# Two attention layers and a top-8 mixture of experts, four batches

A Trainium2 kernel in raw Bass, and a series of changes to it. Each change is traced through the code, then its result is given.

Each engine runs its own program, and semaphores with explicit counts order the sharing of buffers between engines. In `attend`, 144 blocks per batch pass through a pipeline: Vector adds a query part from `F` to key columns held in the four-slot ring `BR`, Scalar applies Tanh, and the tensor engine turns the result into scores in PSUM. Scalar then takes the exponential into `EB`, Vector masks the diagonal blocks, the tensor engine multiplies by the value ring `XR` into `ACC`, and Pool sums the exponentials into `DS`. The first attention of the next batch runs beside these blocks, and a gate followed by expert layers finishes the computation. Several semaphores start above zero through Pool's `sem_inc` lines, so that the first users of each buffer pass their waits.

## The inputs

The reference program's inputs, by name, type and shape:

~~~text
x: float32 [4, 128, 64, 64]
L0_conv_w1: float32 [64, 128]
L0_conv_b1: float32 [64]
L0_conv_a1: float32 []
L0_conv_w2: float32 [64, 128]
L0_conv_b2: float32 [64]
L0_conv_a2: float32 []
L0_conv_wa: float32 [128, 128]
L0_conv_ba: float32 [128]
L0_conv_aa: float32 []
L1_attn_W1: float32 [256, 16]
L1_attn_b1: float32 [16]
L1_attn_w2: float32 [16, 1]
L1_attn_b2: float32 [1]
L1_ffn_gate_w: float32 [64, 128]
L1_ffn_gate_b: float32 [64]
L1_ffn_weight1: float32 [64, 129, 512]
L1_ffn_weight2: float32 [64, 513, 128]
~~~

## The kernel

This version passes the check below. Parts that the changes do not touch are left out, as marked.

~~~python
import concourse.bass as bass
from concourse import mybir
from contextlib import ExitStack
BATCH, CH, TOK = 4, 128, 4096
HALF = CH // 2
CHUNK = 512
NCH = TOK // CHUNK
BLK = 128
NBLK = TOK // BLK
PER = CHUNK // BLK
AH = 16
KEYS = CH // AH
UNITS = 4
EXP, HID, OUT = 64, 512, 128
GRP = EXP // 4
PAIR = 2
PPC = NBLK // PAIR
PAIRS = NCH * PPC
SKIP = 2
GN_EPS, LN_EPS, DEN_EPS = 1e-5, 1e-5, 1e-10
_COLS = [("ident", 128), ("gmat", 128), ("tri", 128), ("w12", 128), ("wa", 128), ("gw", 64), ("w1a", 128),
         ("w1b", 8 * 128), ("w2k", 4 * 32), ("ba", 128), ("b12", 1), ("a12", 1), ("b1", 1), ("b2", 1),
# ... lines 23 to 27 left out
NPACK = _n
def blocks_before(c):
    return PER * c * (c + 1) // 2
NB = blocks_before(NCH)
class Block:
    def __init__(self, n, c, jb, diag, first, last):
        self.n, self.c, self.jb, self.diag, self.first, self.last = n, c, jb, diag, first, last
        self.off = 0 if diag is None else BLK * diag
        self.par = self.ring = None
def each_block(eng, emit):
    prev = None
    for c in range(NCH):
        n0, full = blocks_before(c), PER * c
        def blk(jb, ring, diag=None):
            x = Block(n0 + jb, c, jb, diag, isinstance(jb, int) and jb == 0, diag == PER - 1)
            x.par, x.ring = ring % 2, ring
            return x
        if full:
# ... lines 46 to 60 left out
def hybrid_kernel(nc, x, pack, sel, w1, w2, b1all, b2all, out, y2_dram, p_dram, eo_dram):
    f32, bf16 = mybir.dt.float32, mybir.dt.bfloat16
    ALU = mybir.AluOpType
    ACT = mybir.ActivationFunctionType
    AXX = mybir.AxisListType.X
    mm = nc.tensor.matmul
    ctx = ExitStack()
    with ctx:
        def sb(name, shape):
            return ctx.enter_context(nc.sbuf_tensor(name, shape, f32))
        def sem(name):
            return ctx.enter_context(nc.semaphore(name))
        PK = sb("packed", [128, NPACK])
        X = sb("residual", [128, TOK])
        XN = sb("normed_channels", [128, TOK])
        E1 = sb("e1_and_minus_max", [HALF + 1, TOK])
        E2 = sb("e2", [HALF, TOK])
        VT = sb("asm_tokens", [128, NBLK, 128])
        XT = sb("normed_tokens", [128, NBLK, 128])
        F = sb("query_part", [128, TOK])
        SA = sb("conv_prob_sums", [128, TOK])
        S = sb("tanh_slots", [128, UNITS, 4, CHUNK])
        PROB = sb("conv_probs", [128, 2, PAIR, CHUNK])
        E2R = sb("e2_and_ones_ring", [HALF + 1, 2, PAIR * BLK])
        VR = sb("asm_ring", [128, 2, PAIR * 128])
        EB = sb("exp_scores", [128, 2, CHUNK])
        DS = sb("exp_sums", [128, 2, CHUNK])
        ACCS = sb("context_copy", [128, CHUNK])
        RD = sb("recip_denominator", [128, CHUNK])
        B = sb("key_part", [128, TOK // KEYS])
        BR = sb("key_part_ring", [128, PER, CH // KEYS])
        XR = sb("value_ring", [128, PER, 128])
        ONES = sb("ones", [128, 128])
        MX = sb("row_max", [128, NBLK, 4])
        M1 = sb("row_max_all", [128, NBLK])
        NM = sb("rows", [NBLK, 128])
        ST = sb("stats", [128, NBLK, 6])
        MV = sb("mean_var", [128, NBLK, 2])
        RS = sb("rstd", [128, NBLK])
        SM = sb("small", [128, 16])
        TOP = sb("top8", [EXP, 8])
        PL = sb("pooled", [128, EXP, BATCH])
# ... lines 103 to 105 left out
        CA = XN[:, :]
# ... lines 107 to 110 left out
        PT = flat[:, 0:NBLK * EXP].rearrange("p (k e) -> p k e", e=EXP)
        LOG, REM, SELP = E1[0:EXP, :], E2[0:EXP, :], F[0:EXP, :]
        W1G = SA[:, :].rearrange("p (s e h) -> p s e h", s=2, e=4)
        W2G = XN[:, :].rearrange("p (s e c o) -> p s e c o", s=2, e=4, c=4)
        SELB = XC2[0:EXP, 2048:4096]
        B1A = PROB[0:EXP, 0, 0, :]
        B2A = PROB[0:EXP, 0, 1, 0:OUT]
        HS = X[:, 0:HID]
        HT = X[:, 1024:1536].rearrange("p (c m) -> p c m", c=4)
        ES = VT[:, 0:GRP, :]
        EO = XT[0:EXP, 0:BATCH, :]
        YF = [F[:, :], flat[:, 0:TOK]]
        PF = [E1[0:EXP, :], E2[0:EXP, :]]
        PS = ctx.enter_context(nc.psum_tensor("ps", [128, 8, 512], f32))
        ACC, DEN, PVB = PS[:, 4, :], PS[:, 5, :], PS[:, 6, :]
        def pk(k, rows=128):
            a, z = _AT[k]
            return PK[0:rows, a:z]
        w1b = pk("w1b").rearrange("p (r m) -> p r m", r=KEYS)
        w2k = pk("w2k").rearrange("p (k m) -> p k m", k=4)
        s_const = sem("consts_loaded")
        s_ones = sem("ones_set")
        s_x = sem("x_to_norm_loaded")
        s_xr = sem("x_residual_loaded")
        s_y2 = sem("y2_saved")
        s_p = sem("probs_saved")
        s_alone = sem("waits_alone")
        s_v = sem("vector_step")
        s_chst = sem("channel_stats_ready")
        s_chsq = sem("channel_squares_ready")
        s_gv = sem("group_variance_ready")
        s_gd = sem("group_stddev_ready")
        s_lv = sem("token_variance_ready")
        s_ld = sem("token_stddev_ready")
        s_xn = sem("gn_ready")
        s_wr = [sem(f"work_bank_ready{i}") for i in range(2)]
        s_wf = [sem(f"work_bank_free{i}") for i in range(2)]
        s_ea = sem("projections_ready")
        s_eh = sem("e_high_parts_ready")
        s_em = sem("e_middle_parts_ready")
        s_mxq = sem("max_scores_ready")
        s_mxd = sem("max_scores_used")
        s_m1 = sem("row_max_ready")
        s_nm = sem("minus_max_ready")
        s_nmr = sem("minus_max_row_loaded")
        s_cz = sem("conv_sums_cleared")
        s_cr = sem("conv_rings_ready")
        s_qk = sem("conv_scores_ready")
        s_pe = sem("conv_probs_ready")
        s_pv = sem("conv_probs_used")
        s_pt1 = sem("conv_pair_summed")
        s_ps = sem("conv_sums_added")
        s_ca = sem("conv_numerator_added")
        s_rr = sem("recip_rows_ready")
        s_rrl = sem("recip_row_loaded")
        s_cm = sem("conv_scaled")
        s_cx = sem("conv_residual_added")
        s_xt = sem("tokens_ready")
        s_kr = sem("query_and_key_parts_ready")
        s_br = sem("key_parts_copied")
        s_vr = sem("value_ring_ready")
        s_sum = sem("sums_ready")
        s_th = sem("tanh_ready")
        s_tu = sem("tanh_used")
        s_ex = sem("exp_ready")
        s_mk = sem("exp_masked")
        s_ep = sem("exp_used_by_product")
        s_es = sem("exp_used_by_sum")
        s_dc = sem("context_chunk_ready")
        s_da = sem("context_copied")
        s_dd = sem("denominator_used")
        s_dx = sem("context_added")
        s_lx = sem("gate_max_ready")
        s_le = sem("gate_exp_ready")
        s_sp = sem("selected_ready")
        s_pt = sem("selected_tokens_ready")
        s_pl = sem("pooled_ready")
        s_ec = sem("expert_consts_loaded")
        s_w = [sem(f"ffn_weights_loaded{i}") for i in range(2)]
        s_wu = sem("ffn_weights_used")
        s_h = sem("ffn_hidden_ready")
        s_g = sem("ffn_gelu_ready")
        s_ht = sem("ffn_hidden_transposed")
        s_htc = sem("ffn_hidden_copied")
        s_oc = sem("ffn_out_copied")
        s_eo = sem("expert_out_saved")
        s_eol = sem("expert_out_loaded")
        s_fl = [sem(f"final_inputs_loaded{i}") for i in range(2)]
        s_fm = sem("final_product_ready")
        s_fa = sem("final_added")
        s_out = [sem(f"out_saved{i}") for i in range(2)]
        SECTIONS = {
            "prep": [("gn", 2), ("e", 2 * NCH), ("max", 1)],
            "ln": [("t", NCH), ("c", NCH), ("f", NCH), ("b", 1)],
            "gate": [("t", NCH), ("c", NCH), ("l", NCH), ("p", 4), ("pl", 1)],
            "fin": [("den", 1), ("row", 1), ("bc", NCH)],
        }
        def uses(section, step, i):
            n = 0
# ... lines 210 to 221 left out
        def total(*sections):
            return [sum(TOTALS[k][p] for k in sections) for p in range(2)]
        TOTALS = {}
# ... lines 225 to 229 left out
        PRO, ITER = total("prep", "fin"), total("ln", "prep", "gate", "fin")
        def before(section, b, p):
            first = isinstance(b, int) and b == 0
            if section == "prep":
                return 0 if first else (b - 1) * ITER[p] + PRO[p] + total("ln")[p]
            if section == "fin":
                return total("prep")[p] if first else (b - 1) * ITER[p] + PRO[p] + total("ln", "prep", "gate")[p]
            n = b * ITER[p] + PRO[p]
            if section == "gate":
                last = isinstance(b, int) and b == BATCH - 1
                n = n + (total("ln") if last else total("ln", "prep"))[p]
            return n
        def bank(section, step, i=0):
            return PS[:, 6 + uses(section, step, i)[0], :]
        def used(section, step, i=0):
            return s_wf[uses(section, step, i)[0]]
        def written(section, step, i=0):
            return s_wr[uses(section, step, i)[0]]
        def bank_ready(eng, section, b, step, i=0):
            p, n = uses(section, step, i)
            eng.wait_ge(s_wr[p], before(section, b, p) + n + 1)
        def bank_free(eng, section, b, step, i=0, alone=False):
            p, n = uses(section, step, i)
            (wait_alone if alone else wait)(eng, s_wf[p], before(section, b, p) + n + 1)
        def bank_read(eng, section, b, step, i=0):
            p, n = uses(section, step, i)
            eng.wait_ge(s_wf[p], before(section, b, p) + n + 2)
        def wait(eng, sm, value):
            eng.wait_ge(sm, value)
        def wait_alone(eng, sm, value):
            eng.wait_ge(sm, value)
            eng.sem_inc(s_alone, 1)
# ... lines 262 to 274 left out
        def beside(cur):
            if cur is None or cur.c < SKIP or (cur.c == NCH - 1 and cur.diag is not None):
                return None
            return cur.n - blocks_before(SKIP)
        def alone_pairs(eng, emit):
            for u in range(PER):
                emit(u, u, u == 0)
            with eng.Fori(1, PAIRS // PER) as h:
                for u in range(PER):
                    emit(PER * h + u, u, False)
        def cols(p):
            if isinstance(p, int):
                return p // PPC * CHUNK, p % PPC * (PAIR * BLK)
            return (p // PPC) * CHUNK, (p % PPC) * (PAIR * BLK)
        block = ctx.enter_context(nc.Block())
        @block.sync
        def _(sp):
            sp.dma_start(PK[:, :], pack).then_inc(s_const, 16)
            def prep(b):
                if not isinstance(b, int):
                    wait_alone(sp, s_kr, b)
                sp.dma_start(XN[:, :], rows(x, b)).then_inc(s_x, 16)
                sp.wait_ge(s_nm, b + 1)
                sp.dma_start(E1[HALF:HALF + 1, :], NM[:, :]).then_inc(s_nmr, 16)
            def rows(dram, b):
                return dram[b] if isinstance(b, int) else dram[bass.ds(b, 1), :, :].rearrange("a c t -> (a c) t")
            def conv_alone():
                pass
            def finalize(b):
                if not isinstance(b, int):
                    wait_alone(sp, s_y2, 16 * b)
                    wait_alone(sp, s_lv, 2 * b)
                sp.dma_start(X[:, :], rows(x, b)).then_inc(s_xr, 16)
                sp.wait_ge(s_rr, b + 1)
                sp.dma_start(E1[HALF:HALF + 1, :], NM[:, :]).then_inc(s_rrl, 16)
            def norm(b):
                pass
            def attend(b, conv):
                wait_alone(sp, s_dx, (b + 1) * NCH)
                sp.dma_start(rows(y2_dram, b), X[:, :]).then_inc(s_y2, 16)
            def gate(b):
                wait_alone(sp, s_sp, b + 1)
                sp.dma_start(rows(p_dram, b), SELP).then_inc(s_p, 16)
# ... lines 318 to 322 left out
            sp.dma_start(B2A, b2all).then_inc(s_ec, 16)
            for g in range(GRP):
                if g >= 2:
                    sp.wait_ge(s_wu, g - 1)
                sp.dma_start(W1G[:, g % 2, :, :], w1[4 * g:4 * g + 4, 0:CH, :].rearrange("e d h -> d e h"))\
                    .then_inc(s_w[g % 2], 16)
                for q in range(4):
                    sp.dma_start(W2G[:, g % 2, q, :, :], w2[4 * g + q, 0:HID, :].rearrange("(c p) o -> p c o", p=128))\
                        .then_inc(s_w[g % 2], 16)
            sp.wait_ge(s_oc, GRP)
            eo_v = eo_dram.rearrange("b (g q) o -> q b g o", q=4)
            for q in range(4):
                sp.dma_start(eo_v[q], ES[32 * q:32 * q + BATCH, :, :]).then_inc(s_eo, 16)
            sp.wait_ge(s_p, BATCH * 16)
            for b in range(BATCH):
                i = b % 2
                if b >= 2:
                    sp.wait_ge(s_out[i], 16)
                sp.dma_start(YF[i], y2_dram[b]).then_inc(s_fl[i], 16)
                sp.dma_start(PF[i], p_dram[b]).then_inc(s_fl[i], 16)
                if b == 0:
                    sp.wait_ge(s_eo, 64)
                    sp.dma_start(EO, eo_dram.rearrange("b e o -> e b o")).then_inc(s_eol, 16)
                if b >= 1:
                    sp.wait_ge(s_fa, NCH * b)
                    sp.dma_start(out[b - 1], YF[1 - i]).then_inc(s_out[1 - i], 16)
            sp.wait_ge(s_fa, NCH * BATCH)
            sp.dma_start(out[BATCH - 1], YF[(BATCH - 1) % 2]).then_inc(s_out[(BATCH - 1) % 2], 16)
            sp.wait_ge(s_out[0], 32)
            sp.wait_ge(s_out[1], 32)
        @block.gpsimd
        def _(pool):
            pool.memset(ONES[:, :], 1.0).then_inc(s_ones, 1)
            pool.wait_ge(s_ones, 1)
            pool.memset(E2R[HALF:HALF + 1, :, :], 1.0).then_inc(s_ones, 1)
            pool.sem_inc(s_wf[0], 1)
            pool.sem_inc(s_wf[1], 1)
            pool.sem_inc(s_pv, 2)
            pool.sem_inc(s_ps, 2)
            for s_one in (s_pe, s_ca, s_da, s_dd, s_sum):
                pool.sem_inc(s_one, 1)
            pool.sem_inc(s_tu, UNITS)
            pool.sem_inc(s_ep, 4)
            pool.sem_inc(s_es, 2)
            def prep(b):
                wait_alone(pool, s_m1, b + 1)
                if not (isinstance(b, int) and b == 0):
                    wait_alone(pool, s_cx, b * NCH)
                pool.memset(CA, 0.0).then_inc(s_cz, 1)
                pool.memset(SA[:, :], 0.0).then_inc(s_cz, 1)
                pool.wait_ge(s_cz, 2 * b + 2)
            def rings(b, p, slot):
                wait_alone(pool, s_pv, b * PAIRS + p + 1)
                kc = cols(p)[1]
                pool.tensor_copy(E2R[0:HALF, slot % 2, :], E2[:, bass.ds(kc, PAIR * BLK)])
                pool.tensor_copy(VR[:, slot % 2, :], XC2[:, bass.ds(kc, PAIR * BLK)]).then_inc(s_cr, 1)
            def conv_sum(b, p, slot):
                pool.wait_ge(s_pe, b * PAIRS + p + 2)
                pool.wait_ge(s_ps, b * PAIRS + p + 2)
                pool.tensor_tensor(T2[:, :], PROB[:, slot % 2, 0, :], PROB[:, slot % 2, 1, :], ALU.add).then_inc(s_pt1, 1)
                pool.wait_ge(s_pt1, b * PAIRS + p + 1)
                sc = SA[:, bass.ds(cols(p)[0], CHUNK)]
                pool.tensor_tensor(sc, sc, T2[:, :], ALU.add).then_inc(s_ps, 1)
            def conv_alone():
                pool.wait_ge(s_ea, 1)
                def pair(p, slot, first):
                    rings(0, p, slot)
                    if not first:
                        conv_sum(0, p - 1, slot - 1)
                alone_pairs(pool, pair)
                conv_sum(0, PAIRS - 1, 3)
            def finalize(b):
                pass
            def norm(b):
                pass
            def attend(b, conv):
                pool.wait_ge(s_kr, b + 1)
                def step(cur, prev):
                    p = beside(cur) if conv else None
                    if cur is not None:
                        n = b * NB + cur.n
                        wait_alone(pool, s_ep, n + 1)
                        pool.tensor_copy(XR[:, cur.ring, :],
                                         XT[:, bass.ds(cur.jb, 1), :].rearrange("p a c -> p (a c)")).then_inc(s_vr, 1)
                    if p is not None:
                        rings(b + 1, p, cur.ring)
                    if prev is not None:
                        m = b * NB + prev.n
                        if prev.diag is None:
                            pool.wait_ge(s_ex, m + 1)
                        else:
                            pool.wait_ge(s_mk, b * NBLK + PER * prev.c + prev.diag + 1)
                        w = CHUNK - prev.off
                        dst = DS[:, prev.c % 2, prev.off:CHUNK]
                        if prev.first:
                            wait_alone(pool, s_es, m + 2)
                            pool.tensor_copy(dst, EB[:, prev.par, 0:w]).then_inc(s_es, 1)
                        else:
                            pool.wait_ge(s_es, m + 2)
                            pool.tensor_tensor(dst, dst, EB[:, prev.par, 0:w], ALU.add).then_inc(s_es, 1)
                        q = beside(prev) if conv else None
                        if q is not None:
                            conv_sum(b + 1, q, prev.ring)
                each_block(pool, step)
            def gate(b):
                pass
            schedule(pool, prep, conv_alone, finalize, norm, attend, gate)
        @block.scalar
        def _(act):
            def conv_exp(b, p, slot, banks):
                act.wait_ge(s_qk, b * PAIRS + p + 1)
                act.wait_ge(s_pv, b * PAIRS + p + 1)
                act.wait_ge(s_ps, b * PAIRS + p + 1)
                nc.scalar.activation(PROB[:, slot % 2], PS[:, banks:banks + PAIR, :], ACT.Exp).then_inc(s_pe, 1)
            def prep(b):
                act.wait_ge(s_gv, b + 1)
                nc.scalar.activation(SM[:, 4:5], SM[:, 3:4], ACT.Sqrt).then_inc(s_gd, 1)
                act.wait_ge(s_ea, b + 1)
                nc.scalar.copy(E1P[0:HALF, :], E1[0:HALF, :]).then_inc(s_eh, 1)
                nc.scalar.copy(E2H[0:HALF, :], E2[:, :]).then_inc(s_eh, 1)
                nc.scalar.copy(E2H[HALF:, :], E2[:, :]).then_inc(s_eh, 1)
            def conv_alone():
                alone_pairs(act, lambda p, slot, first: conv_exp(0, p, slot, 2 - 2 * (slot % 2)))
            def finalize(b):
                pass
            def layer_norm(section, b, j, dst):
                act.wait_ge(s_lv, 2 * b + 1 + j)
                nc.scalar.activation(RS[:, :], RS[:, :], ACT.Sqrt).then_inc(s_ld, 1)
                for ch in range(NCH):
                    bank_ready(act, section, b, "c", ch)
                    nc.scalar.copy(dst[:, CHUNK * ch:CHUNK * ch + CHUNK], bank(section, "c", ch)).then_inc(used(section, "c", ch), 1)
            def norm(b):
                layer_norm("ln", b, 0, XN)
                for ch in range(NCH):
                    bank_ready(act, "ln", b, "f", ch)
                    nc.scalar.activation(F[:, CHUNK * ch:CHUNK * ch + CHUNK], bank("ln", "f", ch), ACT.Identity,
                                         bias=pk("b1")).then_inc(used("ln", "f", ch), 1)
                bank_ready(act, "ln", b, "b")
                nc.scalar.copy(B[:, :], bank("ln", "b")).then_inc(used("ln", "b"), 1)
            def attend(b, conv):
                def finish(prev):
                    m = b * NB + prev.n
                    w = CHUNK - prev.off
                    act.wait_ge(s_tu, UNITS * m + 2 * UNITS)
                    act.wait_ge(s_ep, m + 3)
                    act.wait_ge(s_es, m + 1)
                    nc.scalar.activation(EB[:, prev.par, 0:w], PS[:, prev.par, 0:w], ACT.Exp,
                                         bias=pk("b2")).then_inc(s_ex, 1)
                def step(cur, prev):
                    for k in range(UNITS if cur is not None else 0):
                        n = b * NB + cur.n
                        w = CHUNK - cur.off
                        act.wait_ge(s_sum, UNITS * n + k + 2)
                        nc.scalar.activation(S[:, k, :, 0:w], S[:, k, :, 0:w], ACT.Tanh).then_inc(s_th, 1)
                        if k == 1 and prev is not None:
                            finish(prev)
                    if cur is None:
                        finish(prev)
                    p = beside(cur) if conv else None
                    if p is not None:
                        conv_exp(b + 1, p, cur.ring, 2)
                each_block(act, step)
            def gate(b):
                layer_norm("gate", b, 1, XC2)
                act.wait_ge(s_lx, b + 1)
                nc.scalar.activation(LOG, LOG, ACT.Exp, bias=SM[0:EXP, 5:6], accum_out=SM[0:EXP, 6:7]).then_inc(s_le, 1)
            schedule(act, prep, conv_alone, finalize, norm, attend, gate)
            for g in range(GRP):
                act.wait_ge(s_h, g + 1)
                if g >= 1:
                    act.wait_ge(s_ht, g)
                nc.scalar.activation(HS, PS[:, g % 2, :], ACT.Gelu).then_inc(s_g, 1)
        @block.tensor
        def _(pe):
            pe.wait_ge(s_const, 16)
            pe.wait_ge(s_ones, 2)
            def transposes(section, b, step, ch, src):
                bank_free(pe, section, b, step, ch)
                for u in range(PER):
                    last = nc.tensor.transpose(bank(section, step, ch)[:, BLK * u:BLK * u + BLK], src(PER * ch + u), pk("ident"))
                last.then_inc(written(section, step, ch), 1)
            def prep(b):
                pe.wait_ge(s_chst, b + 1)
                bank_free(pe, "prep", b, "gn", 0)
                mm(bank("prep", "gn", 0)[:, 0:1], pk("gmat"), MV[:, 0, 0:1], start=True, stop=True).then_inc(written("prep", "gn", 0), 1)
                pe.wait_ge(s_chsq, b + 1)
                bank_free(pe, "prep", b, "gn", 1)
                mm(bank("prep", "gn", 1)[:, 0:1], pk("gmat"), SM[:, 2:3], start=True, stop=True).then_inc(written("prep", "gn", 1), 1)
                pe.wait_ge(s_xn, b + 1)
                for ch in range(NCH):
                    i = 2 * ch
                    bank_free(pe, "prep", b, "e", i)
# ... lines 515 to 522 left out
                with pe.Fori(0, 4) as h:
                    for ib in range(NBLK):
                        if ib >= 2:
                            wait_alone(pe, s_mxd, b * (4 * NBLK) + h * NBLK + (ib - 1))
                        for u in range(2):
                            for e2 in (E2H, E2M):
                                last = mm(PS[:, 2 * (ib % 2) + u, :], E1P[:, BLK * ib:BLK * ib + BLK],
                                          e2[:, bass.ds(h * 1024 + 512 * u, 512)], start=(e2 is E2H), stop=(e2 is E2M))
                        last.then_inc(s_mxq, 1)
                    wait_alone(pe, s_mxd, b * (4 * NBLK) + h * NBLK + NBLK)
# ... lines 533 to 535 left out
            def scores(b, p, slot, banks):
                pe.wait_ge(s_cr, b * PAIRS + p + 1)
                if banks == 2 and not (isinstance(b, int) and b == 0):
                    wait_alone(pe, s_pe, b * PAIRS + p + 1)
                elif not (isinstance(p, int) and p < 1):
                    wait_alone(pe, s_pe, p)
                qc = cols(p)[0]
                for u in range(PAIR):
                    last = mm(PS[:, banks + u, :], E2R[:, slot % 2, BLK * u:BLK * u + BLK], E1[:, bass.ds(qc, CHUNK)],
                              start=True, stop=True)
                last.then_inc(s_qk, 1)
            def values(b, p, slot):
                pe.wait_ge(s_pe, b * PAIRS + p + 2)
                pe.wait_ge(s_ca, b * PAIRS + p + 1)
                for u in range(PAIR):
                    last = mm(PVB, VR[:, slot % 2, BLK * u:BLK * u + BLK], PROB[:, slot % 2, u, :],
                              start=(u == 0), stop=(u == PAIR - 1))
                last.then_inc(s_pv, 1)
            def conv_alone():
                pe.wait_ge(s_nmr, 16)
                def pair(p, slot, first):
                    scores(0, p, slot, 2 - 2 * (slot % 2))
                    if not first:
                        values(0, p - 1, slot - 1)
                alone_pairs(pe, pair)
                values(0, PAIRS - 1, 3)
            def finalize(b):
                pe.wait_ge(s_ps, b * PAIRS + PAIRS + 2)
                pe.wait_ge(s_ca, b * PAIRS + PAIRS + 1)
                bank_free(pe, "fin", b, "den")
                for i in range(NBLK):
# ... lines 567 to 591 left out
            def attend(b, conv):
                def finish(prev):
                    m = b * NB + prev.n
                    w = CHUNK - prev.off
                    if prev.diag is None:
                        pe.wait_ge(s_ex, m + 1)
                    else:
                        pe.wait_ge(s_mk, b * NBLK + PER * prev.c + prev.diag + 1)
                    pe.wait_ge(s_vr, m + 1)
                    if prev.first:
                        pe.wait_ge(s_da, b * NCH + prev.c + 1)
                    mm(ACC[:, prev.off:CHUNK], XR[:, prev.ring, :], EB[:, prev.par, 0:w],
                       start=prev.first, stop=True, skip_group_check=True).then_inc(s_ep, 1)
                    if prev.last:
                        pe.wait_ge(s_es, m + 3)
                        pe.wait_ge(s_dd, b * NCH + prev.c + 1)
                        mm(DEN, ONES[:, :], DS[:, prev.c % 2, :], start=True, stop=True).then_inc(s_dc, 1)
                def step(cur, prev):
# ... lines 610 to 614 left out
                    if p1 is not None:
                        values(b + 1, p1, prev.ring)
                    n = b * NB + cur.n
                    w = CHUNK - cur.off
                    for k in range(UNITS):
                        pe.wait_ge(s_th, UNITS * n + k + 1)
                        for q in range(4):
                            last = mm(PS[32 * q:32 * q + 32, cur.par, 0:w], w2k[:, k, :], S[:, k, q, 0:w],
                                      start=(k == 0), stop=(k == UNITS - 1))
                        last.then_inc(s_tu, 1)
                        if k == 1 and p is not None:
                            scores(b + 1, p, cur.ring, 2)
                        if k == 2 and prev is not None:
                            finish(prev)
# ... lines 629 to 658 left out
            def up(g):
                pe.wait_ge(s_w[g % 2], 80 * (g // 2 + 1))
                if g >= 2:
                    pe.wait_ge(s_g, g - 1)
                mm(PS[:, g % 2, :], SELB[:, 128 * g:128 * g + 128], B1A, start=True, stop=True, skip_group_check=True)
                for q in range(4):
                    last = mm(PS[32 * q:32 * q + BATCH, g % 2, :], PL[:, 4 * g + q, :], W1G[:, g % 2, q, :],
                              start=False, stop=True, skip_group_check=True)
                last.then_inc(s_h, 1)
# ... lines 668 to 698 left out
        def _(dve):
            v = nc.vector
            STEPS = {"prep": 35, "fin": 1, "norm": 17, "attend": 16, "gate": 22}
            at = {}
            def steps_before(section, b):
                pro = STEPS["prep"] + STEPS["fin"]
                it = sum(STEPS.values())
                upto = {"norm": [], "prep": ["norm"], "attend": ["norm", "prep"], "gate": ["norm", "prep", "attend"],
                        "fin": ["norm", "prep", "attend", "gate"]}[section]
                if section in ("prep", "fin"):
                    if isinstance(b, int) and b == 0:
                        return 0 if section == "prep" else STEPS["prep"]
                    b = b - 1
                elif isinstance(b, int) and b == BATCH - 1:
                    upto = [k for k in upto if k != "prep"]
                return b * it + (pro + sum(STEPS[k] for k in upto))
            def linker(section, b):
                start = steps_before(section, b)
                at[section] = 0
                def link(ins, alone=False):
                    at[section] += 1
                    ins.then_inc(s_v, 1)
                    (wait_alone if alone else wait)(dve, s_v, start + at[section])
                return link
            def prep(b):
# ... lines 724 to 767 left out
                with dve.Fori(0, 4) as h:
                    for ib in range(NBLK):
                        dve.wait_ge(s_mxq, b * (4 * NBLK) + h * NBLK + (ib + 1))
                        v.tensor_reduce(MX[:, ib, bass.ds(h, 1)], PS[:, 2 * (ib % 2):2 * (ib % 2) + 2, :]
                                        .rearrange("p u n -> p (u n)"), AXX, ALU.max).then_inc(s_mxd, 1)
                dve.wait_ge(s_mxd, b * (4 * NBLK) + 4 * NBLK)
# ... lines 774 to 779 left out
            def conv_add(b, p):
                dve.wait_ge(s_pv, b * PAIRS + p + 3)
                dve.wait_ge(s_ca, b * PAIRS + p + 1)
                cc = CA[:, bass.ds(cols(p)[0], CHUNK)]
                v.tensor_tensor(cc, cc, PVB, ALU.add).then_inc(s_ca, 1)
            def conv_alone():
                dve.wait_ge(s_cz, 2)
                def pair(p, slot, first):
                    if not first:
                        conv_add(0, p - 1)
                alone_pairs(dve, pair)
                conv_add(0, PAIRS - 1)
# ... lines 792 to 815 left out
                                  y.rearrange("p (u c) -> p u c", u=PER)).then_inc(used(section, "t", ch), 1)
                    for u in range(PER):
                        last = v.bn_aggr(MV[:, PER * ch + u, :], ST[:, PER * ch + u, :])
                    link(last)
                bank_read(dve, section, b, "t", NCH - 2)
                bank_read(dve, section, b, "t", NCH - 1)
                v.tensor_scalar(RS[:, :], MV[:, :, 1], LN_EPS, None, ALU.add).then_inc(s_lv, 1)
                dve.wait_ge(s_ld, 2 * b + 1 + j)
                link(v.reciprocal(RS[:, :], RS[:, :]))
                for i in range(NBLK):
                    v.tensor_scalar(XT[:, i, :], XT[:, i, :], MV[:, i, 0:1], RS[:, i:i + 1], ALU.subtract, ALU.mult)\
                        .then_inc(s_xt, 1)
            def norm(b):
                link = linker("norm", b)
                dve.wait_ge(s_cx, (b + 1) * NCH)
                layer_norm("ln", b, 0, link)
                bank_read(dve, "ln", b, "f", NCH - 2)
                bank_read(dve, "ln", b, "f", NCH - 1)
                bank_read(dve, "ln", b, "b")
                dve.sem_inc(s_kr, 1)
                assert at["norm"] == STEPS["norm"], at
            def attend(b, conv):
                link = linker("attend", b)
                def normalize(c):
                    done = b * NCH + c
                    dve.wait_ge(s_dc, done + 1)
                    v.tensor_copy(ACCS[:, :], ACC).then_inc(s_da, 1)
                    v.tensor_scalar(RD[:, :], DEN, DEN_EPS, None, ALU.add).then_inc(s_dd, 1)
                    dve.wait_ge(s_da, done + 2)
                    dve.wait_ge(s_dd, done + 2)
                    link(v.reciprocal(RD[:, :], RD[:, :]))
                    link(v.tensor_tensor(T1[:, :], ACCS[:, :], RD[:, :], ALU.mult))
                    xc = X[:, CHUNK * c:CHUNK * c + CHUNK]
                    v.tensor_tensor(xc, xc, T1[:, :], ALU.add).then_inc(s_dx, 1)
                def step(cur, prev):
                    if cur is not None:
                        n = b * NB + cur.n
                        w = CHUNK - cur.off
                        q0 = CHUNK * cur.c + cur.off
                        if cur.ring == 0:
                            dve.wait_ge(s_sum, UNITS * n + 1)
                            v.tensor_copy(BR[:, :, :].rearrange("p u k -> p (u k)"),
                                          B[:, bass.ds(cur.jb * 16, PER * 16)]).then_inc(s_br, 1)
                            dve.wait_ge(s_br, (b * NB + cur.n) // PER + 1)
                        for k in range(UNITS):
                            dve.wait_ge(s_tu, UNITS * n + k + 1)
                            for q in range(4):
                                last = v.tensor_scalar(S[:, k, q, 0:w], F[:, q0:q0 + w],
                                                       BR[:, cur.ring, 4 * q + k:4 * q + k + 1], None, ALU.add)
                            last.then_inc(s_sum, 1)
                    if prev is not None and prev.diag is not None:
                        dve.wait_ge(s_ex, b * NB + prev.n + 1)
                        e = EB[:, prev.par, 0:BLK]
                        v.tensor_tensor(e, e, pk("tri"), ALU.mult).then_inc(s_mk, 1)
                    p = beside(prev) if conv and prev is not None else None
                    if p is not None:
                        conv_add(b + 1, p)
                    if prev is not None and prev.last:
                        normalize(prev.c)
                if conv:
                    dve.wait_ge(s_cz, 2 * b + 4)
                each_block(dve, step)
                dve.wait_ge(s_dx, (b + 1) * NCH)
                assert at["attend"] == STEPS["attend"], at
            def gate(b):
                link = linker("gate", b)
                layer_norm("gate", b, 1, link)
                for ch in range(NCH):
                    bank_ready(dve, "gate", b, "l", ch)
                    v.tensor_scalar(LOG[:, CHUNK * ch:CHUNK * ch + CHUNK], bank("gate", "l", ch)[0:EXP, :],
                                    pk("gb", EXP), None, ALU.add).then_inc(used("gate", "l", ch), 1)
                bank_read(dve, "gate", b, "l", NCH - 2)
                bank_read(dve, "gate", b, "l", NCH - 1)
                link(v.tensor_reduce(SM[0:EXP, 4:5], LOG, AXX, ALU.max))
                v.tensor_scalar(SM[0:EXP, 5:6], SM[0:EXP, 4:5], -1.0, None, ALU.mult).then_inc(s_lx, 1)
                dve.wait_ge(s_le, b + 1)
                link(v.reciprocal(SM[0:EXP, 7:8], SM[0:EXP, 6:7]))
                link(v.tensor_scalar(LOG, LOG, SM[0:EXP, 7:8], None, ALU.mult), alone=True)
                link(v.max(TOP[:, :], LOG), alone=True)
                link(v.match_replace(REM, TOP[:, :], LOG, 0.0))
                v.tensor_tensor(SELP, LOG, REM, ALU.subtract).then_inc(s_sp, 1)
                for t in range(4):
                    bank_ready(dve, "gate", b, "p", t)
# ... lines 899 to 903 left out
                bank_ready(dve, "gate", b, "pl")
                v.tensor_copy(PL[:, :, bass.ds(b, 1)], bank("gate", "pl")[:, 0:EXP][:, :, None]).then_inc(used("gate", "pl"), 1)
                bank_read(dve, "gate", b, "pl")
                dve.sem_inc(s_pl, 1)
# ... lines 908 to 923 left out
def kernel(**inputs):
# ... lines 925 to 930 left out
    def put(name, value, rows=128):
        s, e = _AT[name]
        pack[0:rows, s:e] = value
# ... lines 934 to 940 left out
    put("w1a", np.tile(W1[0:128], (1, 8)))
# ... lines 942 to 952 left out
    put("b1", np.tile(a["L1_attn_b1"], 8)[:, None])
# ... lines 954 to 967 left out
    args = [nc.dram_tensor(f"in_{k}", v.shape, f32, kind="ExternalInput").ap() for k, v in arrays.items()]
    args.append(nc.dram_tensor("out_0", (BATCH, CH, TOK), f32, kind="ExternalOutput").ap())
    args.append(nc.dram_tensor("y2_scratch", (BATCH, CH, TOK), f32, kind="Internal").ap())
    args.append(nc.dram_tensor("p_scratch", (BATCH, EXP, TOK), f32, kind="Internal").ap())
    args.append(nc.dram_tensor("eo_scratch", (BATCH, EXP, OUT), f32, kind="Internal").ap())
# ... lines 973 to 976 left out
~~~

## The check

Each version is built for the chip and then run in the instruction-level simulator with its race detector on. The run must end, and the outputs must be finite and agree with the reference within bounds. A version can fail by a data race (a PSUM bank conflict among them), a semaphore race, a deadlock, NaN or inf, wrong values, a read of memory that it has not written, or a refusal by the build. The simulator fills memory that was never written with NaN and refuses most reads of bytes that still belong to an earlier tile.

## Change 1, to the kernel above

~~~diff
--- before.py
+++ after.py
@@ -167,7 +167,7 @@
         s_cx = sem("conv_residual_added")
         s_xt = sem("tokens_ready")
         s_kr = sem("query_and_key_parts_ready")
-        s_br = sem("key_parts_copied")
+        s_br = sem("key_ring_ready")
         s_vr = sem("value_ring_ready")
         s_sum = sem("sums_ready")
         s_th = sem("tanh_ready")
@@ -359,7 +359,7 @@
             pool.sem_inc(s_wf[1], 1)
             pool.sem_inc(s_pv, 2)
             pool.sem_inc(s_ps, 2)
-            for s_one in (s_pe, s_ca, s_da, s_dd, s_sum):
+            for s_one in (s_pe, s_ca, s_da, s_dd):
                 pool.sem_inc(s_one, 1)
             pool.sem_inc(s_tu, UNITS)
             pool.sem_inc(s_ep, 4)
@@ -402,6 +402,7 @@
                     if cur is not None:
                         n = b * NB + cur.n
                         wait_alone(pool, s_ep, n + 1)
+                        pool.tensor_copy(BR[:, cur.ring, :], B[:, bass.ds(cur.jb * 16, 16)]).then_inc(s_br, 1)
                         pool.tensor_copy(XR[:, cur.ring, :],
                                          XT[:, bass.ds(cur.jb, 1), :].rearrange("p a c -> p (a c)")).then_inc(s_vr, 1)
                     if p is not None:
@@ -472,7 +473,7 @@
                     for k in range(UNITS if cur is not None else 0):
                         n = b * NB + cur.n
                         w = CHUNK - cur.off
-                        act.wait_ge(s_sum, UNITS * n + k + 2)
+                        act.wait_ge(s_sum, UNITS * n + k + 1)
                         nc.scalar.activation(S[:, k, :, 0:w], S[:, k, :, 0:w], ACT.Tanh).then_inc(s_th, 1)
                         if k == 1 and prev is not None:
                             finish(prev)
~~~

Pool gains a per-block copy into `BR` that increments the relabelled `s_br`, `s_sum` loses its initial increment, and Scalar's wait on `s_sum` drops by one. Two things are to be checked: whether Vector's wait for `UNITS * n + 1` on `s_sum` can be met by increments issued before it, and whether the copies into `BR` by Pool and Vector are ordered against each other.

The line `for s_one in (s_pe, s_ca, s_da, s_dd):` no longer raises `s_sum`, so it starts at 0. Its increments now come from `last.then_inc(s_sum, 1)` inside Vector's unit loop. At n = 0 Vector meets `dve.wait_ge(s_sum, UNITS * n + 1)`, which asks for 1. The wait precedes that loop on the same engine, so all four increments of block 0 lie behind it.

The circle is closed: Vector is parked with `s_sum` at 0. Scalar's lowered wait also asks for 1, so no Tanh runs and `s_th` stays 0. The tensor engine needs `s_th` at 1, so no score matmul of `attend` runs. Nothing is left that can release Vector, and the kernel deadlocks.

At the second place, Pool's copy waits on `s_kr`, raised before Vector's `attend`, and on `s_ep`, already 4, and neither covers Vector's copy. That is a second fault, but Vector's copy stands after the wait that never passes. Pool is the only writer of `BR` that runs, so the deadlock is met first.

Verdict: it deadlocks.

Result: the version deadlocked.

~~~text
DeadlockException: Deadlock detected!
simulate(): machine quiescent with 23 timeline(s) still parked — deadlock:
  Core 0: DVE waits for an instruction of its own.
  The program has branches, so an instruction said to be still to come may never run.
  Core 0: DVE is stuck at I-18842 (TensorCopy, kernel.py:858): sums_ready (Sem143) is 0 and must be >= 1. DVE I-18852 (TensorScalarPtr, kernel.py:864) would add 1, but comes 6 instructions after this wait, on the same engine; 671 more instructions would add to it.
  Core 0: PE is stuck at I-9718 (Matmult, kernel.py:623): tanh_ready (Sem144) is 0 and must be >= 1. ACT I-4109 (Activation, kernel.py:477) would add 1, but ACT is stuck at it; 671 more instructions would add to it.
  Core 0: SP is stuck at I-80 (EventSemaphore, just before kernel.py:314): context_add
~~~

## Change 2, to the kernel above

~~~diff
--- before.py
+++ after.py
@@ -167,7 +167,7 @@
         s_cx = sem("conv_residual_added")
         s_xt = sem("tokens_ready")
         s_kr = sem("query_and_key_parts_ready")
-        s_br = sem("key_parts_copied")
+        s_br = sem("key_ring_ready")
         s_vr = sem("value_ring_ready")
         s_sum = sem("sums_ready")
         s_th = sem("tanh_ready")
@@ -359,7 +359,7 @@
             pool.sem_inc(s_wf[1], 1)
             pool.sem_inc(s_pv, 2)
             pool.sem_inc(s_ps, 2)
-            for s_one in (s_pe, s_ca, s_da, s_dd, s_sum):
+            for s_one in (s_pe, s_ca, s_da, s_dd):
                 pool.sem_inc(s_one, 1)
             pool.sem_inc(s_tu, UNITS)
             pool.sem_inc(s_ep, 4)
@@ -402,6 +402,7 @@
                     if cur is not None:
                         n = b * NB + cur.n
                         wait_alone(pool, s_ep, n + 1)
+                        pool.tensor_copy(BR[:, cur.ring, :], B[:, bass.ds(cur.jb * 16, 16)]).then_inc(s_br, 1)
                         pool.tensor_copy(XR[:, cur.ring, :],
                                          XT[:, bass.ds(cur.jb, 1), :].rearrange("p a c -> p (a c)")).then_inc(s_vr, 1)
                     if p is not None:
@@ -472,7 +473,7 @@
                     for k in range(UNITS if cur is not None else 0):
                         n = b * NB + cur.n
                         w = CHUNK - cur.off
-                        act.wait_ge(s_sum, UNITS * n + k + 2)
+                        act.wait_ge(s_sum, UNITS * n + k + 1)
                         nc.scalar.activation(S[:, k, :, 0:w], S[:, k, :, 0:w], ACT.Tanh).then_inc(s_th, 1)
                         if k == 1 and prev is not None:
                             finish(prev)
@@ -852,11 +853,7 @@
                         n = b * NB + cur.n
                         w = CHUNK - cur.off
                         q0 = CHUNK * cur.c + cur.off
-                        if cur.ring == 0:
-                            dve.wait_ge(s_sum, UNITS * n + 1)
-                            v.tensor_copy(BR[:, :, :].rearrange("p u k -> p (u k)"),
-                                          B[:, bass.ds(cur.jb * 16, PER * 16)]).then_inc(s_br, 1)
-                            dve.wait_ge(s_br, (b * NB + cur.n) // PER + 1)
+                        dve.wait_ge(s_br, n + 1)
                         for k in range(UNITS):
                             dve.wait_ge(s_tu, UNITS * n + k + 1)
                             for q in range(4):
~~~

The filling of `BR` moves from Vector, four slots at a time, to Pool, one slot per block, with the counts of `s_br` and `s_sum` adjusted. Two things are to be checked: whether Pool's wait on `s_ep` places each write of `BR[:, cur.ring, :]` after Vector's last read of that slot, and whether `s_kr` orders Pool's read of `B` after Scalar's write of it.

`s_ep` starts at 4 and gains one per product matmul, so Pool's `wait_alone(pool, s_ep, n + 1)` at n = 4 means that block 0's product is done. That product waits for block 0's Exp, directly or through the mask. The Exp waits for 8 on `s_tu`: the initial 4 and block 0's four score groups. Each group waits for a Tanh, and each Tanh for `UNITS * n + k + 1` on `s_sum`, which without an initial increment is Vector's add group k. Vector's queue is strict FIFO, as the Trainium skill's PSUM page says, so all 16 adds have read slot 0 before its refill. In return, `dve.wait_ge(s_br, n + 1)` counts only Pool's copies, one per block from 0.

Scalar's copy into `B` increments `used("ln", "b")`. Vector's `bank_read(dve, "ln", b, "b")` counts the initial 1, the bank's earlier uses and this one, and stands before `dve.sem_inc(s_kr, 1)`. Pool waits for that. Scalar's next write of `B` follows its Tanh for block 143, whose adds waited for Pool's last copy. Both places hold.

Verdict: it passes the check.

Result: the version passed the check.

## Change 3, on top of change 2

~~~diff
--- before.py
+++ after.py
@@ -853,7 +853,10 @@
                         n = b * NB + cur.n
                         w = CHUNK - cur.off
                         q0 = CHUNK * cur.c + cur.off
-                        dve.wait_ge(s_br, n + 1)
+                        if cur.ring == 0:
+                            v.tensor_copy(BR[:, :, :].rearrange("p u k -> p (u k)"),
+                                          B[:, bass.ds(cur.jb * 16, PER * 16)]).then_inc(s_br, 1)
+                            dve.wait_ge(s_br, (b * NB + cur.n) // PER + 1)
                         for k in range(UNITS):
                             dve.wait_ge(s_tu, UNITS * n + k + 1)
                             for q in range(4):
~~~

Vector's per-block wait on `s_br` is replaced by its own four-slot copy into `BR`, with a wait once per four blocks, while Pool's per-block copy stays. Two things are to be checked: whether Vector's copy into `BR` is ordered against Pool's writes and Vector's earlier reads of those slots, and whether `s_br` reaches the awaited value only after Vector's copy has finished.

At n = 0 Pool reaches its copy into `BR[:, cur.ring, :]` through `pool.wait_ge(s_kr, b + 1)` and `wait_alone(pool, s_ep, n + 1)`. `s_kr` was raised at the end of Vector's `norm`, before Vector's `attend`, and `s_ep` already holds 4. Vector's restored copy writes all four slots with no wait of its own in `step`. The earlier `dve.wait_ge(s_cz, 2 * b + 4)` counts Pool's memsets in `prep`, not its copies into `BR`. Pool's write of slot 0 and Vector's write across slots 0 to 3 therefore have no order in either direction: a data race. Vector's latest reads of slot 3 are uncovered as well, since nothing waits on `s_sum` before the copy, but that matters only from n = 4, when slots are reused.

For the second place, `s_br` is raised by both engines. Vector asks for 1 at n = 0 and 2 at n = 4. Pool's first four copies can supply 4, so neither wait shows that Vector's copy has finished. Passing early on Pool's increment needs Pool's write complete, so the unordered pair of writes is met first.

Verdict: it fails with a data race.

Result: the version failed with a data race.

~~~text
RaceCondition: Single-core race (core 0)
WRITE(key_part_ring) without proper synchronization with prior op WRITE(key_part_ring) which is DVE instruction #663, but this WRITE is only synchronized with DVE instructions through #661.
Prior Instruction I-18835 : DVE TensorCopy wait:S[conv_sums_cleared]>=R[DVE_tmp_18832] out=[dt.float32@key_part_ring_set:[[64, 128], [1, 64]]] in=[dt.float32@key_part_set:[[512, 128], [1, 64]]]  update:S[key_ring_ready]++1
Current Instruction I-453 :  PL TensorCopy out=[dt.float32@key_part_ring_set:[[64, 128], [1, 16]]] in=[dt.float32@key_part_set:[[512, 128], [1, 16]]]  update:S[key_ring_ready]++1
~~~
